# Filler memsets between the indirect row gathers on the GpSimd queue in a raw-semaphore GNN edge kernel

A Trainium2 kernel in raw Bass, reviewed for correctness before it was run.

## The reference

~~~python
import numpy as np
import jax
import jax.numpy as jnp
def _softmax(x, axis=-1):
    return jax.nn.softmax(x, axis=axis)
def _gelu(x):
    return jax.nn.gelu(x, approximate=True)
def _silu(x):
    return jax.nn.silu(x)
def _sigmoid(x):
    return jax.nn.sigmoid(x)
def _layernorm(x, axis=-1, eps=1e-05):
    m = jnp.mean(x, axis=axis, keepdims=True)
    v = jnp.var(x, axis=axis, keepdims=True)
    return (x - m) / jnp.sqrt(v + eps)
def _scatter_add(tgt, idx, src, axis=0):
    return tgt.at[idx].add(src)
def _segment_sum(src, seg, n):
    return jax.ops.segment_sum(src, seg, n)
kernel_name = 'mk_gnn_resnorm_d1_gnn_r8_23a17b'
def setup_inputs(seed: int=0):
    np.random.seed(seed)
    _w = jnp.asarray
    def _rec_inputs():
        import jax
        import jax.numpy as jnp
        _gk = jax.random.key(seed)
        x = -0.000202 + 1 * jax.random.normal(jax.random.fold_in(_gk, 1), (12500, 160), jnp.float32)
        src = jax.random.randint(jax.random.fold_in(_gk, 2), (400000,), 0, 12500, jnp.int32)
        dst = jax.random.randint(jax.random.fold_in(_gk, 3), (400000,), 0, 12500, jnp.int32)
        _o = jnp.argsort(dst, stable=True)
        src = src[_o]
        dst = dst[_o]
        edge_attr_4 = 0.0012443 + 1.0001 * jax.random.normal(jax.random.fold_in(_gk, 12), (400000, 4), jnp.float32)
        edge_attr_64 = 0.000127647 + 1.00004 * jax.random.normal(jax.random.fold_in(_gk, 13), (400000, 64), jnp.float32)
        node_vec1 = jax.random.uniform(jax.random.fold_in(_gk, 14), (12500, 1), jnp.float32, 0.0, 1)
        return (x, src, dst, edge_attr_4, edge_attr_64, node_vec1)
    x, src, dst, edge_attr_4, edge_attr_64, node_vec1 = _rec_inputs()
    def _L0_gnn_setup():
        import jax, jax.numpy as jnp
        import numpy as np
        N, E = (5000, 80000)
        S_IN, V_IN = (64, 32)
        S_MID, V_MID = (96, 128)
        S_OUT, V_OUT = (96, 32)
        R = 64
        FC_HID = 64
        W_NUMEL = 64 + 64 + 32 + 32 + 32
        NUM_NEIGHBORS = 16.0
        def _inv(d):
            return 1.0 / jnp.sqrt(jnp.float32(d))
        def _forward(node_features, node_attr, edge_attr, edge_scalars, lin1_ws, lin1_wv, fc_w1, fc_w2, sc_ws, sc_wv, lin2_ws, lin2_wv, edge_src, edge_dst):
            n = node_features.shape[0]
            s = node_features[:, :S_IN]
            v = node_features[:, S_IN:].reshape(n, V_IN, 3)
            a = node_attr
            sc_s = s @ sc_ws * a * _inv(S_IN)
            sc_v = jnp.einsum('nci,cd->ndi', v, sc_wv) * a[:, :, None] * _inv(V_IN)
            h_s = s @ lin1_ws * a * _inv(S_IN)
            h_v = jnp.einsum('nci,cd->ndi', v, lin1_wv) * a[:, :, None] * _inv(V_IN)
            hid = jax.nn.silu(edge_scalars @ fc_w1 * _inv(R))
            w = hid @ fc_w2 * _inv(FC_HID)
            w1, w2, w3, w4, w5 = jnp.split(w, [64, 128, 160, 192], axis=-1)
            es = h_s[edge_src]
            ev = h_v[edge_src]
            e0 = edge_attr[:, :1]
            e1 = edge_attr[:, 1:4]
            m_s1 = w1 * es * e0
            m_s2 = w4 * jnp.einsum('eci,ei->ec', ev, e1) * _inv(3)
            m_v1 = (w2 * es)[:, :, None] * e1[:, None, :]
            m_v2 = w3[:, :, None] * ev * e0[:, :, None]
            m_v3 = w5[:, :, None] * jnp.cross(ev, e1[:, None, :]) * _inv(2)
            mid_s = jnp.concatenate([m_s1, m_s2], axis=-1)
            mid_v = jnp.concatenate([m_v1, m_v2, m_v3], axis=1)
            inv_nn = 1.0 / jnp.sqrt(jnp.float32(NUM_NEIGHBORS))
            agg_s = jax.ops.segment_sum(mid_s, edge_dst, num_segments=n) * inv_nn
            agg_v = jax.ops.segment_sum(mid_v, edge_dst, num_segments=n) * inv_nn
            o_s = agg_s @ lin2_ws * a * _inv(S_MID)
            o_v = jnp.einsum('nci,cd->ndi', agg_v, lin2_wv) * a[:, :, None] * _inv(V_MID)
            pre_s = sc_s + o_s
            pre_v = sc_v + o_v
            scalars = jax.nn.silu(pre_s[:, :64])
            gates = jax.nn.sigmoid(pre_s[:, 64:96])
            gated = gates[:, :, None] * pre_v
            return jnp.concatenate([scalars, gated.reshape(n, 3 * V_OUT)], axis=-1)
        key = jax.random.key(seed)
        ks = jax.random.split(key, 13)
        return {'node_features': jax.random.normal(ks[0], (N, S_IN + 3 * V_IN), jnp.float32), 'node_attr': jnp.ones((N, 1), jnp.float32), 'edge_src': jax.random.randint(ks[1], (E,), 0, N), 'edge_dst': jax.random.randint(ks[2], (E,), 0, N), 'edge_attr': jax.random.normal(ks[3], (E, 4), jnp.float32), 'edge_scalars': jax.random.normal(ks[4], (E, R), jnp.float32), 'lin1_ws': jax.random.normal(ks[5], (S_IN, S_IN), jnp.float32), 'lin1_wv': jax.random.normal(ks[6], (V_IN, V_IN), jnp.float32), 'fc_w1': jax.random.normal(ks[7], (R, FC_HID), jnp.float32), 'fc_w2': jax.random.normal(ks[8], (FC_HID, W_NUMEL), jnp.float32), 'sc_ws': jax.random.normal(ks[9], (S_IN, S_OUT), jnp.float32), 'sc_wv': jax.random.normal(ks[10], (V_IN, V_OUT), jnp.float32), 'lin2_ws': jax.random.normal(ks[11], (S_MID, S_OUT), jnp.float32), 'lin2_wv': jax.random.normal(ks[12], (V_MID, V_OUT), jnp.float32)}
    _L0_gnn_all = _L0_gnn_setup()
    _L0_gnn_in = {k: v for k, v in _L0_gnn_all.items() if k in ('lin1_ws', 'lin1_wv', 'fc_w1', 'fc_w2', 'sc_ws', 'sc_wv', 'lin2_ws', 'lin2_wv')}
    del _L0_gnn_all
    return {'x': x, 'src': src, 'dst': dst, 'edge_attr_4': edge_attr_4, 'edge_attr_64': edge_attr_64, 'node_vec1': node_vec1, 'L0_gnn_lin1_ws': _L0_gnn_in['lin1_ws'], 'L0_gnn_lin1_wv': _L0_gnn_in['lin1_wv'], 'L0_gnn_fc_w1': _L0_gnn_in['fc_w1'], 'L0_gnn_fc_w2': _L0_gnn_in['fc_w2'], 'L0_gnn_sc_ws': _L0_gnn_in['sc_ws'], 'L0_gnn_sc_wv': _L0_gnn_in['sc_wv'], 'L0_gnn_lin2_ws': _L0_gnn_in['lin2_ws'], 'L0_gnn_lin2_wv': _L0_gnn_in['lin2_wv']}
def reference(x, src, dst, edge_attr_4, edge_attr_64, node_vec1, L0_gnn_lin1_ws, L0_gnn_lin1_wv, L0_gnn_fc_w1, L0_gnn_fc_w2, L0_gnn_sc_ws, L0_gnn_sc_wv, L0_gnn_lin2_ws, L0_gnn_lin2_wv):
    import jax
    import jax.numpy as jnp
    def _L0_gnn_ref(node_features, node_attr, edge_src, edge_dst, edge_attr, edge_scalars, lin1_ws, lin1_wv, fc_w1, fc_w2, sc_ws, sc_wv, lin2_ws, lin2_wv):
        import jax, jax.numpy as jnp
        import numpy as np
        N, E = (5000, 80000)
        S_IN, V_IN = (64, 32)
        S_MID, V_MID = (96, 128)
        S_OUT, V_OUT = (96, 32)
        R = 64
        FC_HID = 64
        W_NUMEL = 64 + 64 + 32 + 32 + 32
        NUM_NEIGHBORS = 16.0
        def _inv(d):
            return 1.0 / jnp.sqrt(jnp.float32(d))
        def _forward(node_features, node_attr, edge_attr, edge_scalars, lin1_ws, lin1_wv, fc_w1, fc_w2, sc_ws, sc_wv, lin2_ws, lin2_wv, edge_src, edge_dst):
            n = node_features.shape[0]
            s = node_features[:, :S_IN]
            v = node_features[:, S_IN:].reshape(n, V_IN, 3)
            a = node_attr
            sc_s = s @ sc_ws * a * _inv(S_IN)
            sc_v = jnp.einsum('nci,cd->ndi', v, sc_wv) * a[:, :, None] * _inv(V_IN)
            h_s = s @ lin1_ws * a * _inv(S_IN)
            h_v = jnp.einsum('nci,cd->ndi', v, lin1_wv) * a[:, :, None] * _inv(V_IN)
            hid = jax.nn.silu(edge_scalars @ fc_w1 * _inv(R))
            w = hid @ fc_w2 * _inv(FC_HID)
            w1, w2, w3, w4, w5 = jnp.split(w, [64, 128, 160, 192], axis=-1)
            es = h_s[edge_src]
            ev = h_v[edge_src]
            e0 = edge_attr[:, :1]
            e1 = edge_attr[:, 1:4]
            m_s1 = w1 * es * e0
            m_s2 = w4 * jnp.einsum('eci,ei->ec', ev, e1) * _inv(3)
            m_v1 = (w2 * es)[:, :, None] * e1[:, None, :]
            m_v2 = w3[:, :, None] * ev * e0[:, :, None]
            m_v3 = w5[:, :, None] * jnp.cross(ev, e1[:, None, :]) * _inv(2)
            mid_s = jnp.concatenate([m_s1, m_s2], axis=-1)
            mid_v = jnp.concatenate([m_v1, m_v2, m_v3], axis=1)
            inv_nn = 1.0 / jnp.sqrt(jnp.float32(NUM_NEIGHBORS))
            agg_s = jax.ops.segment_sum(mid_s, edge_dst, num_segments=n) * inv_nn
            agg_v = jax.ops.segment_sum(mid_v, edge_dst, num_segments=n) * inv_nn
            o_s = agg_s @ lin2_ws * a * _inv(S_MID)
            o_v = jnp.einsum('nci,cd->ndi', agg_v, lin2_wv) * a[:, :, None] * _inv(V_MID)
            pre_s = sc_s + o_s
            pre_v = sc_v + o_v
            scalars = jax.nn.silu(pre_s[:, :64])
            gates = jax.nn.sigmoid(pre_s[:, 64:96])
            gated = gates[:, :, None] * pre_v
            return jnp.concatenate([scalars, gated.reshape(n, 3 * V_OUT)], axis=-1)
        return _forward(node_features, node_attr, edge_attr, edge_scalars, lin1_ws, lin1_wv, fc_w1, fc_w2, sc_ws, sc_wv, lin2_ws, lin2_wv, edge_src, edge_dst)
    x = _layernorm(x + _L0_gnn_ref(x, node_vec1, src, dst, edge_attr_4, edge_attr_64, L0_gnn_lin1_ws, L0_gnn_lin1_wv, L0_gnn_fc_w1, L0_gnn_fc_w2, L0_gnn_sc_ws, L0_gnn_sc_wv, L0_gnn_lin2_ws, L0_gnn_lin2_wv), axis=-1)
    return x
_drawn_inputs = setup_inputs
def setup_inputs(seed=0):
    import zlib
    import numpy as np
    out = dict(_drawn_inputs(seed))
    spreads = {}
    factors = {}
    for name, (base, spread) in spreads.items():
        noise = np.random.default_rng([zlib.crc32(name.encode()), seed]).standard_normal(out[name].shape)
        drawn = base * np.exp(spread * noise) if base else spread * noise
        out[name] = jnp.asarray(drawn.astype(out[name].dtype))
    for name, factor in factors.items():
        out[name] = (out[name] * factor).astype(out[name].dtype)
    return out
~~~

## The kernel before

This version passed the check below.

Parts that the change does not touch are left out, as marked.

~~~python
from contextlib import ExitStack
import numpy as np
import concourse.bass as bass
from concourse import mybir
F32 = mybir.dt.float32
I32 = mybir.dt.int32
ALU = mybir.AluOpType
ACT = mybir.ActivationFunctionType
AX = mybir.AxisListType
ds = bass.ds
P = 128
N, E = 12500, 400000
S, V, HID = 64, 32, 64
F = S + 3 * V
SO = S + V
WN = 2 * S + 3 * V
PW = 14 * V
K4 = 4
AW = F
TW = AW - P
EPS = 1e-5
TILES = 3128
EP = TILES * P
QT = 4
QUADS = TILES // QT
W = 32
W8 = 8
CHECKS = 9
RING = 8
ROUNDS = QUADS // RING
REST = QUADS - ROUNDS * RING
GROUP = 2
QE = QT * P
CH = QE // 2
# ... lines 35 to 39 left out
NBLK = (N + P - 1) // P
REAL = -(-E // P)
LAST_REAL = REAL - (QUADS - 1) * QT
EARLY_QUAD = QUADS - 2
assert 0 < LAST_REAL <= QT and REST == 6 and ROUNDS == NBLK - 1
LASTN = N - (NBLK - 1) * P
CB = 4
AGG_ROWS = 99 * P
SPARE = N + W
W_ORDER = [(64, 64), (192, 32), (160, 32), (128, 32), (0, 64)]
B5X, B4Z, B2A, B5Y, B2B, B4X, B5Z, B4Y, B3X, B1A = 0, 1, 2, 3, 4, 5, 6, 8, 9, 12
PICK = [(B3X, 1), (B2A, 1), (B5X, 2), (B5X, 1)]
CHUNKS = K4 * F // P
C_W = HID ** -0.5 * 16.0 ** -0.5
C_S = C_W * SO ** -0.5
C_V = C_W * P ** -0.5
# ... lines 56 to 82 left out
def setup_block(nc, io, m):
    with ExitStack() as ctx:
        def sb(name, shape, dt=F32):
            return ctx.enter_context(nc.sbuf_tensor(name, shape, dt))
        def sem(name):
            return ctx.enter_context(nc.semaphore(name))
        SLOTS = 4
# ... lines 90 to 119 left out
        psh = [ctx.enter_context(nc.psum_tensor(f"psh{i}", [P, 2, 512], F32)) for i in range(2)]
        psp = ctx.enter_context(nc.psum_tensor("psp", [P, 512], F32))
        psa = ctx.enter_context(nc.psum_tensor("psa", [P, 512], F32))
        psf = ctx.enter_context(nc.psum_tensor("psf", [P, 512], F32))
# ... lines 124 to 166 left out
        def _(sp):
# ... lines 168 to 192 left out
            sp.wait_ge(m.es_loaded, 16)
        @block.gpsimd
        def _(pool):
            nc.gpsimd.iota(iot[:], pattern=[[1, P]], base=0, channel_multiplier=-1).then_inc(s_iota, 1)
            nc.gpsimd.iota(iotp[:, 0, :], pattern=[[0, P // W8], [1, W8]], base=0, channel_multiplier=0).then_inc(s_iota, 1)
            nc.gpsimd.iota(iotp[:, 1, :], pattern=[[0, K4], [1, K4], [0, W8]], base=0, channel_multiplier=0).then_inc(s_iota, 1)
            nc.gpsimd.iota(iotk[:], pattern=[[1, K4]], base=0, channel_multiplier=0).then_inc(s_iota, 1)
            nc.gpsimd.iota(iotw[:], pattern=[[1, W]], base=0, channel_multiplier=0).then_inc(s_iota, 1)
            nc.gpsimd.iota(iotr[:], pattern=[[P, ROUNDS - 1]], base=P, channel_multiplier=0).then_inc(s_iota, 1)
            nc.gpsimd.iota(m.spare[:], pattern=[[1, 1]], base=SPARE, channel_multiplier=1).then_inc(s_iota, 1)
        @block.vector
        def _(dve):
# ... lines 205 to 255 left out
                    last = nc.vector.tensor_scalar(axis(chunk[:, SO:2 * SO], r, to), l2v[r, part, :], scale, None, ALU.mult)
            then(last)
            dve.wait_ge(s_dst, 32)
            nc.vector.tensor_copy(m.base[:], m.dst[0:1, 0:TILES:QT])
            nc.vector.tensor_tensor(m.local[:], m.dst[:], tbase[:], ALU.subtract)
            for j in range(QT):
                r = slice(W * j, W * j + W)
                nc.vector.tensor_tensor(m.off[r, :, 0], tbase[r, j:TILES:QT], tbase[r, 0:TILES:QT], ALU.subtract)
                nc.vector.tensor_tensor(m.off[r, 1:QUADS, 1], tbase[r, j:TILES - QT:QT], tbase[r, QT:TILES:QT], ALU.subtract)
            nc.vector.memset(m.off[:, 0:1, 1], -1e6)
            nc.vector.tensor_tensor(delta[:], tbase[:, QT:TILES:QT], tbase[:, 0:TILES - QT:QT], ALU.subtract)
            nc.vector.tensor_tensor(fence[:], tbase[:, (2 * RING + 1) * QT:TILES:RING * QT], iotr[:], ALU.subtract)
            then(nc.vector.tensor_tensor(
                after[:].rearrange("p (q t) -> p q t", t=QT), m.dst[:, 0:TILES - QT].rearrange("p (q t) -> p q t", t=QT),
                tbase[:, QT:TILES:QT].unsqueeze(2).to_broadcast([P, QUADS - 1, QT]), ALU.subtract))
            nc.vector.tensor_reduce(ext[:, 0:1], m.local[:], AX.X, ALU.max)
            nc.vector.tensor_reduce(ext[:, 1:2], m.local[:], AX.X, ALU.min)
            nc.vector.tensor_reduce(ext[:, 2:3], m.off[:, :, 0], AX.X, ALU.max)
            nc.vector.tensor_reduce(ext[:, 3:4], m.off[:, :, 0], AX.X, ALU.min)
            nc.vector.tensor_reduce(ext[:, 4:5], delta[:], AX.X, ALU.max)
            nc.vector.tensor_reduce(ext[:, 5:6], delta[:], AX.X, ALU.min)
            nc.vector.tensor_reduce(ext[:, 7:8], fence[:], AX.X, ALU.min)
            then(nc.vector.tensor_reduce(ext[:, 6:7], after[:], AX.X, ALU.max))
            def check(n, value, limit, op):
                return nc.vector.tensor_scalar(bad[:, n:n + 1], value, float(limit), None, op)
            check(0, ext[:, 0:1], W8 - 1, ALU.is_gt)
            check(1, ext[:, 1:2], 0, ALU.is_lt)
            check(2, ext[:, 2:3], W - W8, ALU.is_gt)
            check(3, ext[:, 3:4], 0, ALU.is_lt)
            check(4, ext[:, 4:5], W, ALU.is_gt)
            check(5, ext[:, 5:6], 1, ALU.is_lt)
            check(6, ext[:, 6:7], 0, ALU.is_gt)
            check(8, ext[:, 7:8], 0, ALU.is_lt)
            nc.vector.tensor_copy(place[:, 0:1], tbase[:, 0:1])
            nc.vector.tensor_copy(place[:, 2:3], tbase[:, EARLY_QUAD * QT:EARLY_QUAD * QT + 1])
            then(nc.vector.tensor_copy(place[:, 1:2], tbase[:, TILES - QT:TILES - QT + 1]))
            nc.vector.tensor_scalar(place[:, 0:1], place[:, 0:1], 0.0, None, ALU.is_gt)
            nc.vector.tensor_scalar(place[:, 2:3], place[:, 2:3], float((NBLK - 1) * P), None, ALU.is_lt)
            then(nc.vector.tensor_scalar(place[:, 1:2], place[:, 1:2], float(N - W), None, ALU.is_lt))
            nc.vector.tensor_reduce(bad[:, 7:8], place[:], AX.X, ALU.max).then_inc(s_bad, 1)
            dve.wait_ge(s_badn, 1)
            then(nc.vector.tensor_reduce(badn[:], psf[0:1, 0:CHECKS], AX.X, ALU.add))
            then(nc.vector.tensor_copy(m.misses[:], badn[:]))
        @block.tensor
        def _(pe):
            pe.wait_ge(s_id, 1)
            pe.wait_ge(s_node, 32)
            nc.tensor.transpose(psa[:, 0:NBLK], arow[:], m.ident[0:NBLK, 0:NBLK]).then_inc(s_at, 1)
            pe.wait_ge(s_row, 1)
            for n in range(2):
                ins = nc.tensor.matmul(psp[:, n:n + 1], rowp[:, n, :], ones[0:1, 0:1], start=True, stop=True)
            ins.then_inc(s_place, 1)
            pe.wait_ge(s_lw, 1)
            def out_of(c, b):
                return psh[c % 2][:, b // 2, F * (b % 2):F * (b % 2) + F]
            def chunk(c, i, widths, arrived, free):
                pe.wait_ge(s_xin[c], arrived)
                for v in range(len(widths) // 2):
                    if free:
                        pe.wait_ge(s_hcp, CB * (SLOTS * i + c - 2) + 2 * v + 2)
                    for b in (2 * v, 2 * v + 1):
                        nc.tensor.matmul(out_of(c, b)[0:widths[b], 0:P], xa[:, c, b * P:b * P + widths[b]], lw1[:], start=True,
                                         stop=True)
                    r = slice(S * v, S * v + S)
                    both = psh[c % 2][:, v, 0:2 * F].rearrange("p (b f) -> p b f", f=F)[:, :, P:F]
                    nc.tensor.matmul(both, xz[r, c, :], lw1z[r, :], start=True, stop=True).then_inc(s_hps, 2)
            for c in range(SLOTS):
                chunk(c, 0, [P] * CB, 32, c >= 2)
            with pe.Fori(1, rounds) as i:
                for c in range(SLOTS):
                    chunk(c, i, [P] * CB, 32 * (i + 1), True)
            chunk(0, rounds, [P, LASTN], 32 * rounds + 32, True)
            pe.wait_ge(s_bad, 1)
            nc.tensor.matmul(psf[0:1, 0:CHECKS], ones[:, 0:1], bad[:], start=True, stop=True).then_inc(s_badn, 1)
        @block.scalar
        def _(act):
            for dst, src in loads:
                act.dma_start(dst, src).then_inc(s_w, 16)
            act.wait_ge(s_fc, 1)
            for dst, src in late:
                act.dma_start(dst, src).then_inc(s_w, 16)
            act.dma_start(m.es[:], io["esP"][:, 0:2 * CH]).then_inc(m.es_loaded, 16)
            act.wait_ge(s_a, 1)
            def chunk(c, i, first):
                if not first:
                    act.wait_ge(s_hout[c], 16 * i)
                at = SLOTS * i + c
                for b in range(CB):
                    if b % 2 == 0:
                        act.wait_ge(s_hps, CB * at + b + 2)
                        act.sem_inc(s_tick, 1)
                    nc.scalar.activation(hrow[:, c, b, :], psh[c % 2][:, b // 2, F * (b % 2):F * (b % 2) + F], ACT.Copy,
                                         scale=m.a[:, ds(at * CB + b, 1)]).then_inc(s_hcp, 1)
                act.wait_ge(s_hcp, CB * (at + 1))
                act.dma_start(m.h[ds(at * (CB * P), CB * P), :].rearrange("(b p) f -> p b f", p=P),
                              hrow[:, c, :, :]).then_inc(s_hout[c], 16)
            for c in range(SLOTS):
                chunk(c, 0, True)
            with act.Fori(1, rounds) as i:
                for c in range(SLOTS):
                    chunk(c, i, False)
            act.wait_ge(s_hout[0], 16 * rounds)
            done = CB * chunks
            for b, width in enumerate([P, LASTN]):
                act.wait_ge(s_hps, done + 2)
                nc.scalar.activation(hrow[0:width, 0, b, :], psh[0][0:width, 0, F * b:F * b + F], ACT.Copy,
                                     scale=m.a[0:width, done + b:done + b + 1]).then_inc(s_hcp, 1)
            act.wait_ge(s_hcp, done + 2)
            act.dma_start(m.h[done * P:done * P + P, :], hrow[:, 0, 0, :]).then_inc(s_hout[0], 16)
            act.dma_start(m.h[done * P + P:N, :], hrow[0:LASTN, 0, 1, :]).then_inc(s_hout[0], 16)
def edge_block(nc, io, m):
    with ExitStack() as ctx:
        def sb(name, shape, dt=F32):
            return ctx.enter_context(nc.sbuf_tensor(name, shape, dt))
        def sem(name):
            return ctx.enter_context(nc.semaphore(name))
        es, es_loaded = m.es, m.es_loaded
        hid = sb("hid", [P, 2 * CH])
        idx = sb("idx", [P, 1], I32)
        rows = sb("rows", [P, RING * QT, F])
        prod = sb("prod", [P, 2, QT, PW])
        hot = sb("hot", [P, 2, 2 * QT, W8])
        sel = sb("sel", [P, 2, QT, K4, W8])
        tsum = sb("tsum", [P, 2, PW])
        shifts = sb("shifts", [P, 2, 2, K4, W])
        aggsb = sb("aggsb", [P, 2, AW])
        ag = sb("nag", [P, K4 * AW])
        xr = sb("nxr", [P, F])
        xs = sb("nxs", [S, P])
        xv = sb("nxv", [3 * V, P])
        turned = sb("turned", [P, CHUNKS, P])
        act_s = sb("act_s", [P, S])
        tanh_g = sb("tanh_g", [P, V])
        vec_s = sb("vec_s", [P, 3 * V])
        gate = sb("gate", [P, V])
        y = sb("y", [P, F])
        yn = sb("yn", [P, F])
        stats = sb("stats", [P, 6])
        aggr = sb("aggr", [P, 2])
        rstd = sb("rstd", [P, 1])
        dstrow = sb("dstrow", [P, P], I32)
        same = sb("same", [P, P])
        before = sb("before", [P, P])
        nbefore = sb("nbefore", [P, 2])
        rowf = sb("rowf", [P, 2])
        row = sb("row", [P, 1], I32)
        gsel = sb("gsel", [P, K4, P])
        gsum = sb("gsum", [P, K4 * AW])
        psw = [ctx.enter_context(nc.psum_tensor(f"psw{b}", [P, QT, 256], F32)) for b in range(2)]
        psx = ctx.enter_context(nc.psum_tensor("psx", [P, 2 * CH], F32))
        pst = [ctx.enter_context(nc.psum_tensor(f"pst_e{b}", [P, 512], F32)) for b in range(2)]
        psg = ctx.enter_context(nc.psum_tensor("psg", [P, 512], F32))
        e4_loaded = sem("e4_loaded")
        hid_summed = sem("hid_summed")
        hid_ready = sem("hid_ready")
        w_ready = sem("w_ready")
        loads_seen = sem("loads_seen")
        stores_seen = sem("stores_seen")
        rows_loaded = [sem(f"rows_loaded{u}") for u in range(RING)]
        pad_cleared = sem("pad_cleared")
        hot_ready = sem("hot_ready")
        prod_ready = sem("prod_ready")
        shifts_ready = sem("shifts_ready")
        tiles_summed = sem("tiles_summed")
        tsum_copied = sem("tsum_copied")
        quad_summed = sem("quad_summed")
        agg_copied = sem("agg_copied")
        agg_stored = [sem(f"agg_stored{b}") for b in range(2)]
        n_in = [sem(f"n_in{c}") for c in range(3)]
        n_turned = sem("n_turned")
        n_freed = sem("n_freed")
        n_lin = sem("n_lin")
        n_gate = sem("n_gate")
        n_mul = sem("n_mul")
        n_res = sem("n_res")
        n_stats = sem("n_stats")
        n_aggr = sem("n_aggr")
        n_var = sem("n_var")
        n_std = sem("n_std")
        n_rstd = sem("n_rstd")
        n_norm = sem("n_norm")
        n_out = sem("n_out")
        n_tick = sem("n_tick")
        g_zero = sem("g_zero")
        g_cleared = sem("g_cleared")
        g_es = sem("g_es")
        g_dst = sem("g_dst")
        g_hid = sem("g_hid")
        g_act = sem("g_act")
        g_w = sem("g_w")
        g_idx = sem("g_idx")
        g_seen = sem("g_seen")
        g_rows = sem("g_rows")
        g_prod = sem("g_prod")
        g_step = sem("g_step")
        g_row = sem("g_row")
        g_sum = sem("g_sum")
        g_copy = sem("g_copy")
        g_added = sem("g_added")
        block = ctx.enter_context(nc.Block())
        def weigh(out, w, vec, blocks, frm, axes, n):
            out = out[:, :, V * blocks[0]:V * blocks[0] + 3 * V * len(blocks)] if len(blocks) > 1 and blocks[1] - blocks[0] == 3 \
                else out[:, :, V * blocks[0]:V * blocks[0] + V * len(blocks)]
            if len(blocks) > 1 and blocks[1] - blocks[0] == 3:
                out = out.rearrange("p t (i s c) -> p t i s c", s=3, c=V)[:, :, :, 0, :]
            else:
                out = out.rearrange("p t (i c) -> p t i c", c=V)
            w_part = w[:, :, frm:frm + V].unsqueeze(2).to_broadcast([P, n, len(blocks), V])
            ev = vec[:, :, S + V * axes.start:S + V * axes.stop].rearrange("p t (i c) -> p t i c", c=V)
            return nc.vector.tensor_tensor(out, w_part, ev, ALU.mult)
        def all_products(out, w, vec, n):
            weigh(out, w, vec, (B5X, B5Y, B5Z), S, range(0, 3), n)
            weigh(out, w, vec, (B4X, B4Y), S + V, range(0, 2), n)
            weigh(out, w, vec, (B4Z,), S + V, range(2, 3), n)
            weigh(out, w, vec, (B3X, B3X + 1, B3X + 2), S + 2 * V, range(0, 3), n)
            w2 = out[:, :, V * B2A:V * B2A + 2 * S].rearrange("p t (b s c) -> p t b s c", s=2, c=V)[:, :, :, 0, :]
            halves = "p t (b c) -> p t b c"
            nc.vector.tensor_tensor(w2, w[:, :, 0:S].rearrange(halves, c=V), vec[:, :, 0:S].rearrange(halves, c=V), ALU.mult)
            return nc.vector.tensor_tensor(out[:, :, V * B1A:V * B1A + S], w[:, :, S + 3 * V:WN], vec[:, :, 0:S], ALU.mult)
        def work_bufs(o, y, yn, small, small2):
            o.y, o.yn = y, yn
            o.act_s, o.vec_s = small[:, 0:S], small[:, S:S + 3 * V]
            o.tanh_g, o.gate, o.stats, o.aggr, o.rstd = (
                small2[:, x:z] for x, z in ((0, V), (V, 2 * V), (2 * V, 2 * V + 6), (2 * V + 6, 2 * V + 8), (2 * V + 8, 2 * V + 9)))
            return o
        def input_bufs(o, sums, x_rows, x_s, x_v, turned_sums):
            o.ag, o.xr, o.xs, o.xv, o.turned = sums, x_rows, x_s, x_v, turned_sums
            return o
        def psum_bufs(o, four, last, lin):
            o.four, o.last, o.lin = four, last, lin
            return o
        main = psum_bufs(input_bufs(Shared(), ag[:], xr[:], xs[:], xv[:], turned[:]), psx[:], psx[:, 0:P], psx[:, 0:2 * SO])
        main.y, main.yn, main.act_s, main.vec_s = y[:], yn[:], act_s[:], vec_s[:]
        main.tanh_g, main.gate, main.stats, main.aggr, main.rstd = tanh_g[:], gate[:], stats[:], aggr[:], rstd[:]
        late = psum_bufs(input_bufs(Shared(), ag[:], xr[:], xs[:], xv[:], turned[:]), psx[:], psx[:, 0:P], psx[:, 0:2 * SO])
        work_bufs(late, gsum[:, 0:F], gsum[:, F:2 * F], gsum[:, 2 * F:3 * F], gsum[:, 3 * F:4 * F])
        def spare_bufs(v):
            def slots(x, z):
                return rows[:, 16 * v + x:16 * v + z, :].rearrange("p k f -> p (k f)")
            o = input_bufs(Shared(), slots(0, K4), rows[:, 16 * v + 4, :], rows[0:S, 16 * v + 5, 0:P], rows[0:3 * V, 16 * v + 6, 0:P],
                           slots(11, 15).rearrange("p (c n) -> p c n", n=P))
            work_bufs(o, rows[:, 16 * v + 7, :], rows[:, 16 * v + 8, :], rows[:, 16 * v + 9, :], rows[:, 16 * v + 10, :])
            bank = psw[v][:].rearrange("p t w -> p (t w)")
            return psum_bufs(o, bank[:, 0:512], bank[:, 512:512 + P], bank[:, 512 + P:512 + P + 2 * SO])
        spare = [spare_bufs(v) for v in range(2)]
        @block.sync
        def _(sp):
            miss = sp.value_load(m.misses[0:1, 0:1], min_val=0, max_val=CHECKS * P)
            def node_load(k, width, bufs, c, free):
                if free:
                    sp.wait_ge(n_res, k)
                sp.sem_inc(loads_seen, 1)
                nodes, r = ds(k * P, width), slice(0, width)
                sp.dma_start(bufs.ag[r, :], m.agg[nodes, :]).then_inc(n_in[c], 16)
                sp.dma_start(bufs.xr[r, :], io["x"][nodes, :]).then_inc(n_in[c], 16)
                sp.dma_start(bufs.xs[:, r], io["xT"][0:S, nodes]).then_inc(n_in[c], 16)
                sp.dma_start(bufs.xv[:, r], io["xT"][S:F, nodes]).then_inc(n_in[c], 16)
            def node_store(k, width, bufs):
                sp.wait_ge(n_norm, k + 1)
                sp.sem_inc(loads_seen, 1)
                sp.dma_start(io["out"][ds(k * P, width), :], bufs.yn[0:width, :]).then_inc(n_out, 16)
            def round_of(R, quads, loading, storing):
                if loading:
                    sp.wait_ge(agg_stored[0], 16 * ((RING // 2) * R + 1))
                    sp.sem_inc(loads_seen, 1)
                    node_load(R - 2, P, main, 0, storing)
                if quads < RING:
                    sp.wait_ge(agg_stored[1], 16 * (EARLY_QUAD // 2))
                    node_load(NBLK - 2, P, spare[0], 1, False)
                if storing and quads == RING:
                    node_store(R - 3, P, main)
            with sp.If(miss == 0):
                round_of(2, RING, True, False)
                with sp.Fori(3, ROUNDS) as R:
                    round_of(R, RING, True, True)
                round_of(ROUNDS, REST, True, True)
                for b in range(2):
                    sp.wait_ge(agg_stored[b], 16 * (QUADS // 2))
                node_load(NBLK - 1, LASTN, spare[1], 2, False)
                node_store(ROUNDS - 3, P, main)
                node_store(ROUNDS - 2, P, late)
                node_store(NBLK - 2, P, spare[0])
                node_store(NBLK - 1, LASTN, spare[1])
                sp.wait_ge(n_out, 16 * NBLK)
            with sp.Else():
                sp.wait_ge(g_zero, 1)
                with sp.Fori(0, AGG_ROWS // P) as b:
                    sp.dma_start(m.agg[ds(b * P, P), :], gsum[:]).then_inc(g_cleared, 16)
                sp.wait_ge(g_cleared, 16 * (AGG_ROWS // P))
                def tile(q, u, first):
                    if not first:
                        sp.wait_ge(g_added, 16 * (QT * q + u))
                        sp.sem_inc(loads_seen, 1)
                    h = S * (u % 2)
                    sp.dma_start(es[0:S, 0:P], io["esP"][h:h + S, ds(q * CH + P * (u // 2), P)]).then_inc(g_es, 16)
                    sp.dma_start(dstrow[:], io["dst"][ds(QT * q + u, 1), :].to_broadcast([P, P])).then_inc(g_dst, 16)
                for u in range(QT):
                    tile(0, u, u == 0)
                with sp.Fori(1, QUADS) as q:
                    for u in range(QT):
                        tile(q, u, False)
                sp.wait_ge(g_added, 16 * TILES)
                node_load(0, P, main, 0, False)
                with sp.Fori(1, NBLK - 1) as k:
                    node_store(k - 1, P, main)
                    node_load(k, P, main, 0, True)
                node_store(NBLK - 2, P, main)
                node_load(NBLK - 1, LASTN, main, 0, True)
                node_store(NBLK - 1, LASTN, main)
                sp.wait_ge(n_out, 16 * NBLK)
        @block.gpsimd
        def _(pool):
            miss = pool.value_load(m.misses[0:1, 0:1], min_val=0, max_val=CHECKS * P)
            def gather(q, j, summed):
                u = q % RING
                if summed:
                    pool.wait_ge(tiles_summed, summed)
                t = q * QT + j
                nc.gpsimd.indirect_dma_start(
                    out=rows[:, u * QT + j, :], out_offset=None, in_=m.h,
                    in_offset=bass.IndirectOffsetOnAxis(ap=m.src[:, t:t + 1], axis=0)).then_inc(rows_loaded[u], 16)
            with pool.If(miss == 0):
                for q in range(QUADS):
                    for j in range(QT if q < QUADS - 1 else LAST_REAL):
                        gather(q, j, max(0, q - 2) if j == 0 and q % GROUP == 0 and q >= GROUP else 0)
            with pool.Else():
                with pool.Fori(0, TILES) as t:
                    pool.wait_ge(g_idx, t + 1)
                    pool.sem_inc(g_seen, 1)
                    nc.gpsimd.indirect_dma_start(
                        out=rows[:, 0, :], out_offset=None, in_=m.h,
                        in_offset=bass.IndirectOffsetOnAxis(ap=idx[:, 0:1], axis=0)).then_inc(g_rows, 16)
                    pool.wait_ge(g_copy, t + 1)
                    pool.sem_inc(g_seen, 1)
                    nc.gpsimd.indirect_dma_start(
                        out=m.agg, out_offset=bass.IndirectOffsetOnAxis(ap=row[:, 0:1], axis=0),
                        in_=gsum[:], in_offset=None, compute_op=ALU.add).then_inc(g_added, 16)
        @block.scalar
        def _(act):
            miss = act.value_load(m.misses[0:1, 0:1], min_val=0, max_val=CHECKS * P)
            def load(r):
                act.dma_start(es[:], io["esP"][:, ds(r * (2 * CH), 2 * CH)]).then_inc(es_loaded, 16)
            def load_edges(q):
                tiles = slice(E4_FIRST + q * E4_PIECE, E4_FIRST + (q + 1) * E4_PIECE)
                act.dma_start(m.e4[:, tiles, :], io["e4T"][:, tiles, :]).then_inc(e4_loaded, 16)
            def activate(r, free, following):
                act.wait_ge(hid_summed, r + 1)
                if free:
                    act.wait_ge(w_ready, 2 * r)
                nc.scalar.activation(hid[:], psx[:], ACT.Silu, scale=HID ** -0.5).then_inc(hid_ready, 1)
                if following:
                    load(r + 1)
            def copy_out(q, i, b, free):
                act.wait_ge(quad_summed, q + 1)
                if free:
                    act.wait_ge(agg_stored[b], 16 * i)
                for k in range(K4):
                    r = slice(W * k, W * k + W)
                    ins = nc.scalar.activation(aggsb[r, b, :], picked(psg[r, :], k), ACT.Copy)
                ins.then_inc(agg_copied, 1)
            bases = [act.alloc_register(f"base{u}") for u in range(RING)]
            def load_bases(R, quads):
                act.load(bases[0:quads], m.base[0:1, ds(R * RING, quads)])
            def store(q, i, b, u, free):
                at = act.snap(bases[u], min_val=0, max_val=N - 1)
                act.wait_ge(agg_copied, q + 1)
                act.sem_inc(stores_seen, 1)
                if b:
                    act.wait_ge(agg_stored[0], 16 * (i + 1))
                elif free:
                    act.wait_ge(agg_stored[1], 16 * i)
                act.sem_inc(stores_seen, 1)
                act.dma_start(m.agg[ds(at, W), :].rearrange("n (k c) -> k n c", k=K4),
                              aggsb[:, b, :]).then_inc(agg_stored[b], 16)
            def copy_tiles(q, b):
                act.wait_ge(tiles_summed, q + 1)
                nc.scalar.activation(tsum[:, b, :], pst[b][:, 0:PW], ACT.Copy).then_inc(tsum_copied, 1)
            def node_copy(k, width, bufs):
                act.wait_ge(n_turned, 2 * k + 1)
                src = bufs.four.rearrange("p (c n) -> p c n", c=4)[:, :, 0:width]
                nc.scalar.activation(bufs.turned[:, 0:4, 0:width], src, ACT.Copy).then_inc(n_freed, 1)
            def node_copy_last(k, width, bufs):
                act.wait_ge(n_turned, 2 * k + 2)
                nc.scalar.activation(bufs.turned[:, 4, 0:width], bufs.last[:, 0:width], ACT.Copy).then_inc(n_freed, 1)
            def node_gates(k, width, bufs):
                r, col = slice(0, width), ds(k, 1)
                act.wait_ge(n_lin, k + 1)
                act.sem_inc(n_tick, 1)
                nc.scalar.activation(bufs.act_s[r, :], bufs.lin[r, 0:S], ACT.Silu, scale=m.a[r, col])
                nc.scalar.activation(bufs.tanh_g[r, :], bufs.lin[r, S:SO], ACT.Tanh, scale=m.ahalf[r, col])
                nc.scalar.activation(bufs.vec_s[r, :], bufs.lin[r, SO:2 * SO], ACT.Copy, scale=m.a[r, col]).then_inc(n_freed, 1)
            def node_std(k, width, bufs):
                act.wait_ge(n_var, k + 1)
                nc.scalar.activation(bufs.rstd[0:width, :], bufs.rstd[0:width, :], ACT.Sqrt).then_inc(n_std, 1)
            def round_of(R, quads, first, turning, gating, edges=False):
                rest = quads < RING
                for u in range(quads):
                    i, b = R * (RING // 2) + u // 2, u % 2
                    if b == 0 and not (rest and u == quads - 2):
                        activate(i + 1, True, not (rest and u == quads - 4))
                    if gating and u == 1:
                        node_gates(R - 3, P, main)
                    if turning and u == (3 if rest else 5):
                        node_copy(R - 2, P, main)
                    if turning and u == (4 if rest else 7):
                        node_copy_last(R - 2, P, main)
                    if rest and u == 5:
                        node_gates(R - 2, P, late)
                    if u or not first:
                        copy_out(R * RING + u - 1, i - 1 + b, 1 - b, not first or u >= 3)
                    copy_tiles(R * RING + u, b)
                    if u or not first:
                        store(R * RING + u - 1, i - 1 + b, 1 - b, (u - 1) % RING, not first or u >= 3)
                    if u == 0:
                        load_bases(R, quads)
                    if edges:
                        load_edges(u)
                    if gating and u == 6:
                        node_std(R - 3, P, main)
            with act.If(miss == 0):
                activate(0, False, True)
                round_of(0, RING, True, False, False)
                round_of(1, RING, False, False, False, True)
                round_of(2, RING, False, True, False)
                with act.Fori(3, ROUNDS) as R:
                    round_of(R, RING, False, True, True)
                round_of(ROUNDS, REST, False, True, True)
                node_copy(NBLK - 2, P, spare[0])
                copy_out(QUADS - 1, QUADS // 2 - 1, 1, True)
                store(QUADS - 1, QUADS // 2 - 1, 1, REST - 1, True)
                node_copy_last(NBLK - 2, P, spare[0])
                node_gates(NBLK - 2, P, spare[0])
                node_copy(NBLK - 1, LASTN, spare[1])
                node_copy_last(NBLK - 1, LASTN, spare[1])
                node_gates(NBLK - 1, LASTN, spare[1])
                node_std(ROUNDS - 3, P, main)
                node_std(ROUNDS - 2, P, late)
                node_std(NBLK - 2, P, spare[0])
                node_std(NBLK - 1, LASTN, spare[1])
            with act.Else():
                for q in range(E4_PIECES):
                    load_edges(q)
                with act.Fori(0, TILES) as t:
                    act.wait_ge(g_hid, t + 1)
                    nc.scalar.activation(hid[0:S, 0:P], psx[0:S, 0:P], ACT.Silu,
                                         scale=HID ** -0.5).then_inc(g_act, 1)
                    act.wait_ge(g_sum, t + 1)
                    for h, bank in enumerate(pst):
                        ins = nc.scalar.activation(gsum[:, 2 * AW * h:2 * AW * h + 2 * AW], bank[:, 0:2 * AW], ACT.Copy)
                    ins.then_inc(g_copy, 1)
                def node_all(k, width):
                    node_copy(k, width, main)
                    node_copy_last(k, width, main)
                    node_gates(k, width, main)
                    node_std(k, width, main)
                with act.Fori(0, NBLK - 1) as k:
                    node_all(k, P)
                node_all(NBLK - 1, LASTN)
        @block.vector
        def _(dve):
            miss = dve.value_load(m.misses[0:1, 0:1], min_val=0, max_val=CHECKS * P)
            def window_hits(I, u):
                tiles = ds((I * RING + u) * QT, 2 * QT)
                nc.vector.tensor_tensor(
                    hot[:, u // 2 % 2, :, :], m.win[:, 0:W8].unsqueeze(1).to_broadcast([P, 2 * QT, W8]),
                    m.local[:, tiles].unsqueeze(2).to_broadcast([P, 2 * QT, W8]), ALU.is_equal).then_inc(hot_ready, 1)
# ... lines 722 to 820 left out
            with dve.Else():
                nc.vector.memset(gsum[:], 0.0).then_inc(g_zero, 1)
                dve.wait_ge(e4_loaded, 16 * E4_PIECES)
                STEPS = 6
# ... lines 825 to 962 left out
def build(nc, io):
    with ExitStack() as ctx:
        def sb(name, shape, dt=F32):
            return ctx.enter_context(nc.sbuf_tensor(name, shape, dt))
        m = Shared()
        m.h = nc.dram_tensor("h_table", (N, F), F32).ap()
        m.agg = nc.dram_tensor("agg_table", (AGG_ROWS, K4 * AW), F32).ap()
# ... lines 970 to 989 left out
        m.es_loaded = ctx.enter_context(nc.semaphore("es_loaded"))
        setup_block(nc, io, m)
        edge_block(nc, io, m)
def kernel(x, src, dst, edge_attr_4, edge_attr_64, node_vec1, L0_gnn_lin1_ws, L0_gnn_lin1_wv, L0_gnn_fc_w1,
# ... lines 994 to 1017 left out
    for name, a in arrays.items():
        a = np.ascontiguousarray(a)
        launch[f"in_{name}"] = a
        io[name] = nc.dram_tensor(f"in_{name}", a.shape, mybir.dt.from_np(a.dtype), kind="ExternalInput").ap()
    io["out"] = nc.dram_tensor("out", (N, F), F32, kind="ExternalOutput").ap()
# ... lines 1023 to 1025 left out
~~~

## The change

The fast path of the edge stage gathers one 128-row tile of the node table per indirect DMA, all issued from the GpSimd queue. This version allocates a small `spacer` tile and puts a short GpSimd memset after each gather. The gathers are then issued with a little engine work between them instead of back to back. The data flow, the semaphores and the slow path stay as they were.

~~~diff
--- before.py
+++ after.py
@@ -392,8 +392,9 @@
         yn = sb("yn", [P, F])
         stats = sb("stats", [P, 6])
         aggr = sb("aggr", [P, 2])
         rstd = sb("rstd", [P, 1])
+        spacer = sb("spacer", [P, 16])
         dstrow = sb("dstrow", [P, P], I32)
         same = sb("same", [P, P])
         before = sb("before", [P, P])
         nbefore = sb("nbefore", [P, 2])
@@ -577,8 +578,9 @@
             with pool.If(miss == 0):
                 for q in range(QUADS):
                     for j in range(QT if q < QUADS - 1 else LAST_REAL):
                         gather(q, j, max(0, q - 2) if j == 0 and q % GROUP == 0 and q >= GROUP else 0)
+                        nc.gpsimd.memset(spacer[:], 0.0)
             with pool.Else():
                 with pool.Fori(0, TILES) as t:
                     pool.wait_ge(g_idx, t + 1)
                     pool.sem_inc(g_seen, 1)
~~~

## The check

The check is the build for the chip, then a run in the instruction-level simulator with its race detector on. The run must end, and the outputs must be finite and agree with the reference within bounds. The ways it can end:

A. it passes
B. a data race: two accesses to the same memory (SBUF, PSUM or DRAM) that nothing orders, a PSUM bank conflict among them
C. a semaphore race: a wait that different increments can meet, or an increment or clear that is not ordered with a wait and can change what the wait sees
D. deadlock or hang: instructions wait on each other for ever, whether the build finds the cycle, the simulator stops, or the run times out
E. NaN or inf turns up in an output or on the way
F. wrong values: finite, but they differ from the reference by more than the check allows
G. a read of memory that was never written or still holds another tile's data, or an access out of bounds
H. the build refuses the kernel: no space, an operand or instruction that the hardware rules do not allow, or a check of the builder such as low-precision accumulation
I. the chip stops the program with an error

## The review, before the run

**What is new.** There is one SBUF tensor, `spacer` `[P, 16]` fp32, and one `nc.gpsimd.memset(spacer[:], 0.0)` after each `gather` under `pool.If(miss == 0)`. REAL is 3125, so LAST_REAL is 3125 - 781*4 = 1. The loop issues 781*4 + 1 = 3125 gathers and as many memsets.

**Same-engine writes to `spacer`.** This place deserves the least trust. Every memset writes the same 64 bytes per partition, and no semaphore stands between one memset and the next. Elsewhere the kernel is careful with same-engine read-after-write, as with `then(...)` and the `n_stats`/`n_aggr` semaphores. If the detector demanded completion before any same-engine overlap, it would report the second memset.

Against that, this is write-after-write only, since nothing reads `spacer`. The Trainium skill's GPSIMD Engine Reference gives core k the partitions 16k to 16k+15 of each instruction. The hazard it names is a read of partitions that a different core wrote just before. Here each core rewrites its own partitions with the same zeros, in its own queue order. No other engine names `spacer`.

**Gather ordering.** `pool.wait_ge(tiles_summed, summed)` still stands directly before its own `indirect_dma_start`. The memset follows that DMA, so it cannot come between the wait and the gather.
- For even q from 4 the wait value is q-2, and it covers q and q+1.
- Slots are `q % RING` with RING = 8, so slot reuse needs quads q-8 and q-7 finished. A count of q-2 covers both.
- Later issue only delays writes into `rows`.

**Semaphores.** The memset has no `then_inc` and no wait. Counts on `rows_loaded[u]` stay at 16 per gather. No consumer waits on a Pool compute instruction in the fast path, so no count shifts and no new cycle of waits can form.

**Tail reuse of `rows`.**
- `spare[0]` takes rows 0 to 14, which are in slots 0 to 3. Its load waits for `agg_stored[1]` at 16*390, so odd quads through 779 are stored.
- Quads 780 and 781 sit in slots 4 and 5, rows 16 to 23, inside `spare[1]`. That load waits for both `agg_stored` semaphores at 16*391.
- These are data dependences, and slower gathers do not weaken them.

**SBUF space.** `spacer` adds 64 bytes per partition.
- The edge block's listed tensors come to about 60 KB: `rows` 20,480 bytes, `prod` 14,336, `tsum` 3,584 and many small ones.
- The persistent tables look like about 105 KB: `e4` near 50 KB if it is `[P, 3128, 4]`, then `dst`, `src` and `local` at 12.5 KB each, `off` 6 KB.
- The Trainium skill's SBUF page leaves about 208 KiB usable. Some declarations are hidden, but 64 bytes should fit.
- `dstrow` and every tensor after it move by 64 bytes, which keeps 4-byte alignment.

**Reused addresses from `setup_block`.** `spacer` may lie where a setup tensor lay. The setup loads feed setup compute and the `h` stores must finish before any gather. The block boundary separates the two stages, as it already does for every other edge tensor.

**Legality.** GpSimd memset into SBUF is an ordinary operation and touches no PSUM. The tile starts at partition 0 with unit step.

**Numerics and uninitialised reads.** No value computed from `spacer` reaches an output. The `pad_cleared` and `rows` handling is unchanged. The `Else` path gains no instruction.

**Port contention.** The memset may stall against VectorE two-port modes. That costs time and does not affect correctness.

Chances: A 74%, B 15%, C 2%, D 2%, E 1%, F 1%, G 1%, H 3%, I 1%.

Forecast: A

## The result

The version failed with a data race.

~~~text
RaceCondition: Single-core race (core 0)
WRITE(spacer) without proper synchronization with prior op WRITE(spacer) which is Pool instruction #14, but this WRITE is only synchronized with Pool instructions through #12.
Prior Instruction I-983 :  PL Memset out=[dt.float32@spacer_set:[[16, 128], [1, 16]]] mode=Const constant=0 
Current Instruction I-987 :  PL Memset out=[dt.float32@spacer_set:[[16, 128], [1, 16]]] mode=Const constant=0 
~~~

## The repair

A later version passed the same check. Against the failing version:

~~~diff
--- before.py
+++ after.py
@@ -408,18 +408,19 @@
         psg = ctx.enter_context(nc.psum_tensor("psg", [P, 512], F32))
         e4_loaded = sem("e4_loaded")
         hid_summed = sem("hid_summed")
         hid_ready = sem("hid_ready")
         w_ready = sem("w_ready")
         loads_seen = sem("loads_seen")
         stores_seen = sem("stores_seen")
         rows_loaded = [sem(f"rows_loaded{u}") for u in range(RING)]
         pad_cleared = sem("pad_cleared")
+        spaced = sem("spaced")
         hot_ready = sem("hot_ready")
         prod_ready = sem("prod_ready")
         shifts_ready = sem("shifts_ready")
         tiles_summed = sem("tiles_summed")
         tsum_copied = sem("tsum_copied")
         quad_summed = sem("quad_summed")
         agg_copied = sem("agg_copied")
         agg_stored = [sem(f"agg_stored{b}") for b in range(2)]
         n_in = [sem(f"n_in{c}") for c in range(3)]
@@ -573,19 +574,21 @@
                     pool.wait_ge(tiles_summed, summed)
                 t = q * QT + j
                 nc.gpsimd.indirect_dma_start(
                     out=rows[:, u * QT + j, :], out_offset=None, in_=m.h,
                     in_offset=bass.IndirectOffsetOnAxis(ap=m.src[:, t:t + 1], axis=0)).then_inc(rows_loaded[u], 16)
             with pool.If(miss == 0):
                 for q in range(QUADS):
                     for j in range(QT if q < QUADS - 1 else LAST_REAL):
                         gather(q, j, max(0, q - 2) if j == 0 and q % GROUP == 0 and q >= GROUP else 0)
-                        nc.gpsimd.memset(spacer[:], 0.0)
+                        if q or j:
+                            pool.wait_ge(spaced, q * QT + j)
+                        nc.gpsimd.memset(spacer[:], 0.0).then_inc(spaced, 1)
             with pool.Else():
                 with pool.Fori(0, TILES) as t:
                     pool.wait_ge(g_idx, t + 1)
                     pool.sem_inc(g_seen, 1)
                     nc.gpsimd.indirect_dma_start(
                         out=rows[:, 0, :], out_offset=None, in_=m.h,
                         in_offset=bass.IndirectOffsetOnAxis(ap=idx[:, 0:1], axis=0)).then_inc(g_rows, 16)
                     pool.wait_ge(g_copy, t + 1)
                     pool.sem_inc(g_seen, 1)
~~~

## Which parts matter

Each of these was run through the same check:

- only the part of the repair at lines 417 to 417 (from `hot_ready = sem("hot_ready")`) of the failing version: failed with a data race, as before

## Why

The fault is the bare memset in the GpSimd fast path, issued after every gather:

`nc.gpsimd.memset(spacer[:], 0.0)`

All 3125 of these memsets write the same bytes, `spacer` `[P, 16]`. None carries a `then_inc`, and none has a wait on an earlier one before it. So no semaphore in the loop can tell the queue, or the race detector, that an earlier memset has completed.

The tool message fits this. Both named instructions are `PL Memset` with the same out pattern on `spacer_set`. The current write is "only synchronized with Pool instructions through #12", while the prior write is "Pool instruction #14". The detector does not count issue order on the Pool queue as completion. It wants a semaphore path or an explicit drain between the prior write and the next. It also reports write after write where both writes store zero and nobody reads the tile.

The waits already in the loop do not provide that path. `gather` is called with `max(0, q - 2) if j == 0 and q % GROUP == 0 and q >= GROUP else 0`. At q = 2 the value is 0, so the first `pool.wait_ge(tiles_summed, summed)` comes at q = 4. Sixteen gathers and sixteen memsets are issued before it with no wait at all in the loop.

The later `tiles_summed` waits follow other engines' work on the gathered rows. The gathers announce themselves through `then_inc(rows_loaded[u], 16)`, which is the completion of a DMA. No count there comes from a memset.

The repair has three pieces. `spaced = sem("spaced")` allocates a semaphore. `.then_inc(spaced, 1)` raises it when a memset completes. `pool.wait_ge(spaced, q * QT + j)`, guarded by `if q or j:`, holds the next memset.

Memset number n, counted from 0, has n = q*4 + j, and exactly n memsets precede it. The wait is therefore met only when all of them have completed. It also cannot hang, because all n were issued earlier on the same queue. Only these memsets raise `spaced`.

The declaration alone was run and failed with a data race, as before, so an unused semaphore orders nothing. The increment and the wait do the work together. Neither was run without the other. By reading, an increment with no waiter still orders nothing, and a wait with no increment is never met (not run).

In the detector's terms this is a real cure: it adds the missing order and hides nothing. The result did not depend on `spacer` before or after. Every line of the repair belongs to it.

The evidence does not settle which loop trips I-983 and I-987 belong to, nor how the tool numbers Pool instructions. Removing the memset and its tile gives back the version before, which passed. Giving each memset its own bytes should also remove the report (not run), but 3125 tiles of 64 bytes would take 200,000 bytes per partition and would not fit beside the other tensors.

## On a chip

Harm on a chip is not to be expected: the Trainium skill's GPSIMD Engine Reference says core k serves partitions 16k to 16k+15 of every Pool instruction and starts the next one when its own share is done, so each core would rewrite its own bytes with the same zeros. In the code shown nothing reads `spacer`. No chip run is shown, so this rests on that page and on the code.

## The review in hindsight

The review named the cause but chose another letter. It called the unsynchronised memsets the place that deserves the least trust and wrote: "If the detector demanded completion before any same-engine overlap, it would report the second memset." It then gave B 15%.

The step that went wrong is "Against that, this is write-after-write only, since nothing reads `spacer`", together with the argument about which core owns which partitions. That answers whether the bytes can end up wrong on the chip. The check asks whether anything orders the two writes, and the review assumed without support that harmless writes are exempt.

The code gave a hint the other way. Three other buffers that are rewritten every round sit behind a wait in the lines shown, once they have been used. `hid` is behind `act.wait_ge(w_ready, 2 * r)`, `aggsb` behind `act.wait_ge(agg_stored[b], 16 * i)`, and `hrow` behind `act.wait_ge(s_hout[c], 16 * i)`. Those waits are for readers of the buffers, so they are a hint and not proof of what the detector asks of two bare writes. `spacer` has neither a wait nor an increment.

The review also observed that "The memset has no `then_inc` and no wait" and used it only to show that no count shifts. The same fact shows that no semaphore in the loop records the completion of a memset. The findings on gather order, tail reuse and space are not contradicted by the runs.

## What to carry to other kernels

When an instruction with an output is added to a loop, treat that output as a reused buffer, even if it is scratch that nobody reads. Look for a semaphore that the earlier write, or a later compute instruction of its engine, raises and that the later write waits for, directly or through other instructions, or for an explicit drain between the two. The race detector reported two GpSimd writes with the same value, so place in that queue did not count as order. Declaring a semaphore is not enough: the run with the declaration alone still raced.
